# A change to a kernel

A Trainium2 kernel in raw Bass. Each change is traced through the code before it is run; then its result is given, and at the end why.

## The inputs

From the reference program:

~~~python
kernel_name = 'mk_adaln_ffn_d1_seqx_r4_4272a4'
~~~

The reference program's inputs, by name, type and shape:

~~~text
x: float32 [128, 64, 1024]
cond_128: float32 [128, 128]
L0_cond_W0: float32 [128, 128]
L0_cond_b0: float32 [128]
L0_cond_W1: float32 [128, 128]
L0_cond_b1: float32 [128]
L0_cond_W2: float32 [128, 8]
L0_cond_b2: float32 [8]
L0_cond_weight: float32 [8, 64, 64, 1]
L0_cond_bias_k: float32 [8, 64]
L0_ffn_router_weight: float32 [64, 1024]
L0_ffn_router_bias: float32 [64]
L0_ffn_expert_bias: float32 [64, 1024]
~~~

## The kernel

This version passes the check below. Lines that stand in the diff are not repeated here, as marked.

~~~python
# ... lines 1 to 7 stand in the diff
AX = mybir.AxisListType
P = 128
Q = 32
B, C, H = 128, 64, 1024
K = 8
NE = 64
TOP = 8
D = 128
PAIR = P // C
# ... lines 17 to 53 stand in the diff
        logit_bias = sb("logit_bias", [P, GT, NE])
        logits = sb("logits", [P, GT, NE])
        shifted = sb("shifted", [P, GT, NE])
# ... lines 57 to 79 stand in the diff
        own_slice = sb("own_slice", [P, OS])
        cond_sb = sb("cond_sb", [B, D])
        condT_sb = sb("condT_sb", [D, B])
        w0_sb, w1_sb, w2_sb = sb("w0_sb", [D, D]), sb("w1_sb", [D, D]), sb("w2_sb", [D, K])
        b0_sb, b1_sb, b2_sb = sb("b0_sb", [D, 1]), sb("b1_sb", [D, 1]), sb("b2_sb", [B, K])
        h1T_sb, h2T_sb = sb("h1T_sb", [D, B]), sb("h2T_sb", [D, B])
        att_logits, att_shifted, att_exp = sb("att_logits", [B, K]), sb("att_shifted", [B, K]), sb("att_exp", [B, K])
        att_max, att_total, att_inv = sb("att_max", [B, 1]), sb("att_total", [B, 1]), sb("att_inv", [B, 1])
        att_wide = sb("att_wide", [B, PAIR, K, OS])
        att_diag = sb("att_diag", [P, OS, NJ])
# ... lines 90 to 100 stand in the diff
        router_loaded = sem("router_loaded")
        experts_loaded = sem("experts_loaded")
        x_loaded = [sem(f"x_loaded{s}") for s in range(SLOTS)]
# ... lines 104 to 160 stand in the diff
            sp.dma_start(w1_sb[:], w1).then_inc(net_loaded[1], 16)
            sp.dma_start(b1_sb[:], b1.unsqueeze(1)).then_inc(net_loaded[1], 16)
            sp.dma_start(w2_sb[:], w2).then_inc(net_loaded[2], 16)
            sp.dma_start(b2_sb[:], b2.partition_broadcast(B)).then_inc(net_loaded[2], 16)
# ... lines 165 to 207 stand in the diff
            pool.wait_ge(consts_set, 1)
            pool.affine_select(out=ident[:], in_=ident[:], compare_op=ALU.not_equal, fill=1.0, base=0,
                               pattern=[[-1, P]], channel_multiplier=1).then_inc(consts_set, 1)
            pool.memset(ones[:], 1.0).then_inc(consts_set, 1)
            pool.wait_ge(zeros_set, 1)
            for p in range(PAIR):
                rows = slice(C * p, C * p + C)
                pool.dma_start(w_rows[rows, :, p, :], w_koi.rearrange("k (s g) i -> (k s) g i", g=GS)).then_inc(mats_loaded, 16)
                pool.dma_start(bias_rows[rows, p, :],
                               bias_k.unsqueeze(1).to_broadcast([K, OS, C])).then_inc(mats_loaded, 16)
            pool.wait_ge(r_sum_kept, 1)
            pool.wait_ge(router_loaded, 32)
            pool.wait_ge(ab_kept, 1)
# ... lines 221 to 292 stand in the diff
            nc.scalar.activation(condT_sb[:], condT_ps, ACT.Copy).then_inc(net_act, 1)
            act.wait_ge(net_loaded[0], 48)
            act.wait_ge(net_pe, 2)
            nc.scalar.activation(h1T_sb[:], h1_ps, ACT.Gelu, bias=b0_sb[:, 0:1]).then_inc(net_act, 1)
            act.wait_ge(net_loaded[1], 32)
            act.wait_ge(net_pe, 3)
            nc.scalar.activation(h2T_sb[:], h2_ps, ACT.Gelu, bias=b1_sb[:, 0:1]).then_inc(net_act, 1)
# ... lines 300 to 334 stand in the diff
                last = nc.vector.memset(w_rows[rows, :, 1 - p, :], 0.0)
            last.then_inc(zeros_set, 1)
            nc.vector.memset(z_sb[:, GT, :], 0.0).then_inc(zeros_set, 1)
# ... lines 338 to 343 stand in the diff
            dve.wait_ge(net_dve, 1)
            nc.vector.tensor_reduce(att_max[:], att_logits[:], AX.X, ALU.max).then_inc(net_dve, 1)
            dve.wait_ge(net_dve, 2)
            nc.vector.tensor_scalar(att_shifted[:], att_logits[:], att_max[:, 0:1], None, ALU.subtract).then_inc(net_dve, 1)
            dve.wait_ge(net_act, 4)
            nc.vector.tensor_reduce(att_total[:], att_exp[:], AX.X, ALU.add).then_inc(net_dve, 1)
            dve.wait_ge(net_dve, 4)
            nc.vector.reciprocal(att_inv[:], att_total[:]).then_inc(net_dve, 1)
            dve.wait_ge(net_dve, 5)
# ... lines 353 to 359 stand in the diff
                mine = attT_ps[rows].rearrange("r (j p) -> r p j", p=PAIR)[:, p, :]
# ... lines 361 to 390 stand in the diff
                nc.vector.tensor_reduce(row_max[:], logits[:], AX.X, ALU.max).then_inc(chain, 1)
# ... lines 392 to 400 stand in the diff
                last.then_inc(chain, 1)
                step(4)
                nc.vector.tensor_reduce(sums[:, 1, :], top8[:], AX.X, ALU.add).then_inc(chain, 1)
                for k in range(GT):
                    last = nc.vector.match_replace(rest[:, k, :], top8[:, k, :], expd[:, k, :], 0.0)
                last.then_inc(chain, 1)
                step(5)
                nc.vector.reciprocal(inv_sums[:], sums[:]).then_inc(chain, 1)
# ... lines 409 to 503 stand in the diff
            pe.wait_ge(net_act, 1)
            nc.tensor.matmul(h1_ps, w0_sb[:], condT_sb[:], start=True, stop=True).then_inc(net_pe, 1)
            pe.wait_ge(net_loaded[1], 32)
            pe.wait_ge(net_act, 2)
            nc.tensor.matmul(h2_ps, w1_sb[:], h1T_sb[:], start=True, stop=True).then_inc(net_pe, 1)
# ... lines 509 to 553 stand in the diff
def kernel(**inputs):
    import numpy as _np
    import concourse.bacc as _bacc
    from concourse import mybir as _mybir
    from concourse.bass_utils import run_bass_kernel_spmd as _run
    nc = _bacc.Bacc("TRN2", target_bir_lowering=False, num_devices=1)
    arrays, args = {}, []
    for name in _INS:
        a = _np.ascontiguousarray(inputs[name])
        arrays[f"in_{name}_dram"] = a
        args.append(nc.dram_tensor(f"in_{name}_dram", a.shape, _mybir.dt.from_np(a.dtype), kind="ExternalInput").ap())
    for i, (shape, dtype) in enumerate(_OUTS):
        dt = _mybir.dt.from_np(_np.dtype(dtype))
        args.append(nc.dram_tensor(f"out_{i}_dram", shape, dt, kind="ExternalOutput").ap())
    adaln_ffn_kernel(nc, *args)
    r = _run(nc, [arrays], core_ids=[0])
    got = tuple(r.results[0][f"out_{i}_dram"] for i in range(len(_OUTS)))
    return got[0]
~~~

## The check

Each version is built for the chip and then run in the instruction-level simulator with its race detector on. The run must end, and the outputs must be finite and agree with the reference within bounds. A version can fail by a data race, a semaphore race, a deadlock, NaN or inf, wrong values, a read of memory that it has not written, or a refusal by the build. The simulator fills memory that was never written with NaN and refuses most reads of bytes that still belong to an earlier tile.

## Change 1, to the kernel above

~~~diff
--- before.py
+++ after.py
@@ -1,7 +1,6 @@
 import concourse.bass as bass
 from concourse import mybir
 from contextlib import ExitStack
-import itertools
 FP32 = mybir.dt.float32
 ALU = mybir.AluOpType
 ACT = mybir.ActivationFunctionType
@@ -17,37 +16,31 @@
 NJ = B // PAIR
 GT = 4
 NG = NJ // GT
-TILE = P * H
 HC = H // P
 BANK = 512
 HH = H // BANK
-UNITS = GT * HH
 CU = BANK // P
 OS = 8
 GS = C // OS
-SLOTS = 2 * GT
-STEADY = 4
+SLOTS = 4 * GT
 LN = 96
-AHEAD = 2
 STEPS = 10
 def adaln_ffn_kernel(nc, x, cond, w0, b0, w1, b1, w2, b2, weight, bias_k, router, router_bias, expert_bias, out):
     x_tiles = x.rearrange("b c h -> (b c) h").rearrange("(j p) h -> j p h", p=P)
-    x_flat, out_flat = x.rearrange("b c h -> (b c h)"), out.rearrange("b c h -> (b c h)")
+    out_tiles = out.rearrange("b c h -> (b c) h").rearrange("(j p) h -> j p h", p=P)
     w_koi = weight.rearrange("k o i u -> k o (i u)")
-    def tile_at(flat, start):
-        return flat[bass.ds(start, TILE)].rearrange("(p h) -> p h", p=P)
     ctx = ExitStack()
     with ctx:
         def sb(name, shape):
             return ctx.enter_context(nc.sbuf_tensor(name, shape, FP32))
-        def bank(name):
-            return ctx.enter_context(nc.psum_tensor(name, [P, BANK], FP32))
+        def banks(name, n=1):
+            return ctx.enter_context(nc.psum_tensor(name, [P, n * BANK], FP32))
         def sem(name):
             return ctx.enter_context(nc.semaphore(name))
         x_sb = sb("x_sb", [P, SLOTS, H])
-        xe_sb = sb("xe_sb", [P, GT, PAIR, H])
         xT_sb = sb("xT_sb", [P, HC, GT * P])
         out_sb = sb("out_sb", [P, GT, H])
+        experts_sb = sb("experts_sb", [P, H])
         zT_sb = sb("zT_sb", [P, PAIR * P])
         z_sb = sb("z_sb", [P, GT + 1, NE])
         at_blocks = sb("at_blocks", [P, GT, P])
@@ -57,23 +50,23 @@
         expd = sb("expd", [P, GT, NE])
         rest = sb("rest", [P, GT, NE])
         kept = sb("kept", [P, GT, NE])
+        shares = sb("shares", [P, GT, NE])
         row_max = sb("row_max", [P, GT])
         top8 = sb("top8", [P, GT, TOP])
         sums = sb("sums", [P, 2, GT])
         inv_sums = sb("inv_sums", [P, 2, GT])
+        w_inv = sb("w_inv", [P, GT])
         w_sum = sb("w_sum", [P, 2, GT])
         out_bias = sb("out_bias", [P, 2, GT])
-        w_inv_top = sb("w_inv_top", [C, GT, PAIR])
-        diagonals = sb("diagonals", [C, GT, PAIR, C])
-        shares = sb("shares", [P, GT, NE])
-        mixT_sb = sb("mixT_sb", [P, 2, GT, P])
+        sharesT = sb("sharesT", [P, 2, GT, C])
+        aT_own = sb("aT_own", [P, 2, GT, C])
         aT_all = sb("aT_all", [P, NJ, C])
-        aT_top = sb("aT_top", [C, NJ, PAIR, C])
         ab_all = sb("ab_all", [P, NJ])
         rT_sb = sb("rT_sb", [P, HC, NE])
         r_sum = sb("r_sum", [P, NE])
         rb_sb = sb("rb_sb", [P, NE])
         ident = sb("ident", [P, P])
+        ident_pair = sb("ident_pair", [P, C])
         ones = sb("ones", [P, P])
         act_warm = sb("act_warm", [P, 1])
         own_half = sb("own_half", [P, PAIR])
@@ -90,11 +83,12 @@
         router_sb = sb("router_sb", [NE, H])
         w_rows = sb("w_rows", [P, GS, PAIR, C])
         bias_rows = sb("bias_rows", [P, PAIR, C])
-        xT_ps = [bank("xT_ps0"), bank("xT_ps1")]
-        out_ps = [bank("out_ps0"), bank("out_ps1")]
-        zT_ps, z_ps, logit_ps, net_ps = bank("zT_ps"), bank("z_ps"), bank("logit_ps"), bank("net_ps")
+        xT_ps = [banks("xT_ps0"), banks("xT_ps1")]
+        out_ps = [banks("out_ps0", HH), banks("out_ps1", HH)]
+        z_ps = banks("z_ps")
+        logit_ps = banks("logit_ps")
+        net_ps = xT_ps[1]
         condT_ps, h1_ps, h2_ps, att_ps = net_ps[:, 0:B], net_ps[:, B:2 * B], net_ps[:, 2 * B:3 * B], net_ps[:, 3 * B:3 * B + K]
-        rT_ps, r_sum_ps = z_ps[:, 0:HC * NE], z_ps[:, 0:HC * NE]
         attT_ps, ab_ps = logit_ps[:, 0:B], logit_ps[:, B:B + NJ]
         net_loaded = [sem(f"net_loaded{layer}") for layer in range(3)]
         mats_loaded = sem("mats_loaded")
@@ -104,57 +98,31 @@
         stored = [sem(f"stored{k}") for k in range(GT)]
         consts_set = sem("consts_set")
         zeros_set = sem("zeros_set")
-        net_pe = sem("net_pe")
-        net_act = sem("net_act")
-        net_dve = sem("net_dve")
+        net_pe, net_act, net_dve = sem("net_pe"), sem("net_act"), sem("net_dve")
         rT_done, rT_kept = sem("rT_done"), sem("rT_kept")
         r_sum_done, r_sum_kept = sem("r_sum_done"), sem("r_sum_kept")
         dve_consts = sem("dve_consts")
         ab_done, ab_kept = sem("ab_done"), sem("ab_kept")
         aT_done = sem("aT_done")
         aT_kept_act, aT_kept_dve = sem("aT_kept_act"), sem("aT_kept_dve")
-        aT_top_ready = sem("aT_top_ready")
         xT_done, xT_kept = sem("xT_done"), sem("xT_kept")
         zT_done, zT_kept = sem("zT_done"), sem("zT_kept")
         z_done, z_kept = sem("z_done"), sem("z_kept")
         logits_done = sem("logits_done")
         blocks_ready, logit_bias_ready = sem("blocks_ready"), sem("logit_bias_ready")
+        logit_bias_scaled = sem("logit_bias_scaled")
         shifted_ready, exp_ready = sem("shifted_ready"), sem("exp_ready")
         out_bias_ready = sem("out_bias_ready")
-        w_inv_ready, diagonals_ready = sem("w_inv_ready"), sem("diagonals_ready")
-        mixT_ready = sem("mixT_ready")
+        mix_ready = sem("mix_ready")
         chain = sem("chain")
-        logit_bias_scaled = sem("logit_bias_scaled")
-        xe_ready = sem("xe_ready")
-        out_done = sem("out_done")
-        out_kept = sem("out_kept")
-        def iterations(eng, body, first=1, last=NG):
-            for g in range(first, STEADY):
-                body(g, g % 2)
-            with eng.Fori(0, (last - STEADY) // 2) as n:
-                for parity in range(2):
-                    body(2 * n + (STEADY + parity), parity, n)
-            for g in range(last, NG + 2):
-                body(g, g % 2)
-        def loads(g, parity, n, older=0):
-            return (g - older) // 2 + 1 if n is None else n + STEADY // 2 + 1 - (older if parity == 0 else 0)
-        def stages(g, n):
-            return (True, True, True) if n is not None else (g < NG, 1 <= g <= NG, 2 <= g)
-        def xT_bank(g, u, n=None):
-            if n is None and g == 1:
-                return (xT_ps + out_ps)[u % 4], 2 if u < 2 else 4
-            return xT_ps[u % 2], 2
-        def out_bank(g, u, n=None):
-            if n is None and g >= NG:
-                return (out_ps + xT_ps)[u % 4], 2 if g == NG and u < 2 else 4
-            return out_ps[u % 2], 2
+        out_begun, out_done, out_kept = sem("out_begun"), sem("out_done"), sem("out_kept")
         def aT_slice(s):
             return aT_all[:].rearrange("p j (a s) -> p a j s", s=GS)[:, :, :, s]
         block = ctx.enter_context(nc.Block())
         @block.sync
         def _(sp):
-            def load_x(s):
-                sp.dma_start(x_sb[:, s, :], x_tiles[s]).then_inc(x_loaded[s], 16)
+            def load_x(j):
+                sp.dma_start(x_sb[:, j % SLOTS, :], x_tiles[j]).then_inc(x_loaded[j % SLOTS], 16)
             sp.dma_start(cond_sb[:], cond).then_inc(net_loaded[0], 16)
             sp.dma_start(w0_sb[:], w0).then_inc(net_loaded[0], 16)
             sp.dma_start(b0_sb[:], b0.unsqueeze(1)).then_inc(net_loaded[0], 16)
@@ -165,43 +133,20 @@
             load_x(0)
             sp.dma_start(router_sb[:], router).then_inc(router_loaded, 16)
             sp.dma_start(rb_sb[:], router_bias.partition_broadcast(P)).then_inc(router_loaded, 16)
-            for s in range(1, SLOTS):
-                load_x(s)
+            for j in range(1, 2 * GT):
+                load_x(j)
+            for p in range(PAIR):
+                sp.dma_start(experts_sb[C * p:C * p + C, :], expert_bias).then_inc(experts_loaded, 16)
+            for j in range(2 * GT, SLOTS):
+                load_x(j)
+            for j in range(NJ):
+                if j + SLOTS < NJ:
+                    sp.wait_ge(out_done, j + 1)
+                    load_x(j + SLOTS)
+                sp.wait_ge(out_kept, j + 1)
+                sp.dma_start(out_tiles[j], out_sb[:, j % GT, :]).then_inc(stored[j % GT], 16)
             for k in range(GT):
-                for p in range(PAIR):
-                    sp.dma_start(xe_sb[C:P, k, p, :], expert_bias).then_inc(experts_loaded, 16)
-            names = itertools.count()
-            def early(value):
-                register = sp.alloc_register(f"early{next(names)}")
-                sp.reg_mov(register, value)
-                return sp.snap(register, min_val=0, max_val=UNITS * NG)
-            def body(g, parity, n=None):
-                transposing, _, putting_out = stages(g, n)
-                load_at = [GT * TILE * (g + 1) + TILE * k for k in range(GT)]
-                store_at = [GT * TILE * (g - 2) + TILE * k for k in range(GT)]
-                slot_free = [GT * (g - 1) + k + 1 for k in range(GT)]
-                kept = [UNITS * (g - 2) + HH * (k + 1) for k in range(GT)]
-                if n is not None:
-                    kept = [early(v) for v in kept]
-                for k in range(GT):
-                    if n is not None or (transposing and 1 <= g <= NG - 2):
-                        s = (1 - parity) * GT + k
-                        sp.wait_ge(xe_ready, slot_free[k])
-                        if n is None and g == 1:
-                            sp.wait_ge(xT_done, HH * (k + 1))
-                        sp.dma_start(x_sb[:, s, :], tile_at(x_flat, load_at[k])).then_inc(x_loaded[s], 16)
-                    if putting_out:
-                        if n is None and g == NG + 1 and k == GT - 1:
-                            halves = tile_at(out_flat, store_at[k]).rearrange("p (h n) -> h p n", h=HH)
-                            for h in range(HH):
-                                sp.wait_ge(out_kept, kept[k] - HH + h + 1)
-                                sp.dma_start(halves[h], out_sb[:, k, BANK * h:BANK * h + BANK]).then_inc(stored[k], 16)
-                            continue
-                        sp.wait_ge(out_kept, kept[k])
-                        sp.dma_start(tile_at(out_flat, store_at[k]), out_sb[:, k, :]).then_inc(stored[k], 16)
-            iterations(sp, body, last=NG - 2)
-            for k in range(GT):
-                sp.wait_ge(stored[k], 16 * (NG + (HH - 1 if k == GT - 1 else 0)))
+                sp.wait_ge(stored[k], 16 * NG)
         @block.gpsimd
         def _(pool):
             pool.memset(ident[:], 0.0).then_inc(consts_set, 1)
@@ -221,72 +166,47 @@
             pool.wait_ge(aT_kept_act, GS // 2)
             pool.wait_ge(aT_kept_dve, GS // 2)
             pool.wait_ge(dve_consts, 2)
-            def body(g, parity, n=None):
-                _, routing, _ = stages(g, n)
-                if not routing:
-                    return
-                q = g - 1
-                if n is not None or q >= 1:
-                    pool.wait_ge(logits_done, q)
+            for g in range(NG):
+                tiles = slice(GT * g, GT * g + GT)
+                if g >= 1:
+                    pool.wait_ge(logits_done, g)
                 pool.tensor_tensor(at_blocks[:].rearrange("p k (a c) -> p k a c", a=PAIR),
-                                   aT_all[:, bass.ds(GT * q, GT), :].unsqueeze(2).to_broadcast([P, GT, PAIR, C]),
+                                   aT_all[:, tiles, :].unsqueeze(2).to_broadcast([P, GT, PAIR, C]),
                                    own_half[:].unsqueeze(1).unsqueeze(3).to_broadcast([P, GT, PAIR, C]),
                                    ALU.mult).then_inc(blocks_ready, 1)
-                if n is not None or q >= 1:
-                    pool.wait_ge(shifted_ready, q)
-                pool.tensor_tensor(logit_bias[:], ab_all[:, bass.ds(GT * q, GT)].unsqueeze(2).to_broadcast([P, GT, NE]),
+                if g >= 1:
+                    pool.wait_ge(shifted_ready, g)
+                pool.tensor_tensor(logit_bias[:], ab_all[:, tiles].unsqueeze(2).to_broadcast([P, GT, NE]),
                                    r_sum[:].unsqueeze(1).to_broadcast([P, GT, NE]), ALU.mult).then_inc(logit_bias_scaled, 1)
-                pool.wait_ge(logit_bias_scaled, q + 1)
+                pool.wait_ge(logit_bias_scaled, g + 1)
                 pool.tensor_tensor(logit_bias[:], logit_bias[:], rb_sb[:].unsqueeze(1).to_broadcast([P, GT, NE]),
                                    ALU.add).then_inc(logit_bias_ready, 1)
-                pool.wait_ge(w_inv_ready, q + 1)
-                if n is not None or q >= 1:
-                    pool.wait_ge(mixT_ready, q)
-                pool.tensor_tensor(diagonals[:].rearrange("i k a o -> i (k a) o"),
-                                   ident[0:C, 0:C].unsqueeze(1).to_broadcast([C, GT * PAIR, C]),
-                                   w_inv_top[:].rearrange("i k a -> i (k a)").unsqueeze(2).to_broadcast([C, GT * PAIR, C]),
-                                   ALU.mult).then_inc(diagonals_ready, 1)
-            iterations(pool, body)
         @block.scalar
         def _(act):
-            def keep_xT(g, u, n=None):
-                act.wait_ge(xT_done, UNITS * g + u + 1)
-                k, h = u // HH, u % HH
-                nc.scalar.activation(xT_sb[:, CU * h:CU * h + CU, P * k:P * k + P],
-                                     xT_bank(g, u, n)[0][:].rearrange("p (c t) -> p c t", c=CU), ACT.Copy).then_inc(xT_kept, 1)
-            def keep_out(g, parity, u, n):
-                q, k, h = g - 2, u // HH, u % HH
-                if h == 0 and (n is not None or q >= 1):
-                    act.wait_ge(stored[k], 16 * q)
-                if u == 0:
-                    act.wait_ge(out_bias_ready, q + 1)
-                act.wait_ge(out_done, UNITS * q + u + 1)
-                nc.scalar.activation(out_sb[:, k, BANK * h:BANK * h + BANK], out_bank(g, u, n)[0][:], ACT.Identity,
-                                     bias=out_bias[:, parity, k:k + 1], scale=w_sum[:, parity, k:k + 1]).then_inc(out_kept, 1)
+            def keep_xT(j):
+                for h in range(HH):
+                    act.wait_ge(xT_done, HH * j + h + 1)
+                    nc.scalar.activation(xT_sb[:, CU * h:CU * h + CU, P * (j % GT):P * (j % GT) + P],
+                                         xT_ps[h][:].rearrange("p (c t) -> p c t", c=CU), ACT.Copy).then_inc(xT_kept, 1)
+            def keep_out(j):
+                g, k = j // GT, j % GT
+                if g >= 1:
+                    act.wait_ge(stored[k], 16 * g)
+                if k == 0:
+                    act.wait_ge(out_bias_ready, g + 1)
+                act.wait_ge(out_done, j + 1)
+                nc.scalar.activation(out_sb[:, k, :], out_ps[j % 2][:], ACT.Identity,
+                                     bias=out_bias[:, g % 2, k:k + 1], scale=w_sum[:, g % 2, k:k + 1]).then_inc(out_kept, 1)
             def keep_z(g):
-                act.wait_ge(z_done, g)
+                act.wait_ge(z_done, g + 1)
                 nc.scalar.activation(z_sb[:, 0:GT, :], z_ps[:, 0:GT * NE].rearrange("p (m e) -> p m e", m=GT),
                                      ACT.Copy).then_inc(z_kept, 1)
             def keep_zT(g):
-                act.wait_ge(zT_done, g)
-                nc.scalar.activation(zT_sb[:], zT_ps[:, 0:PAIR * P], ACT.Copy).then_inc(zT_kept, 1)
+                act.wait_ge(zT_done, g + 1)
+                nc.scalar.activation(zT_sb[:], z_ps[:, 0:PAIR * P], ACT.Copy).then_inc(zT_kept, 1)
             def exponentials(g):
-                act.wait_ge(shifted_ready, g)
+                act.wait_ge(shifted_ready, g + 1)
                 nc.scalar.activation(expd[:], shifted[:], ACT.Exp).then_inc(exp_ready, 1)
-            def body(g, parity, n=None):
-                transposing, routing, putting_out = stages(g, n)
-                ahead = AHEAD if n is None and g == 2 else 0
-                if routing and not ahead:
-                    keep_zT(g)
-                for u in range(UNITS + 1):
-                    if transposing and ahead <= u < UNITS:
-                        keep_xT(g, u, n)
-                    if routing and u == 1:
-                        keep_z(g)
-                    if putting_out and u >= 1:
-                        keep_out(g, parity, u - 1, n)
-                    if routing and u == 2:
-                        exponentials(g)
             act.wait_ge(consts_set, 3)
             nc.scalar.activation(act_warm[:], ones[:, 0:1], ACT.Gelu)
             act.wait_ge(net_pe, 1)
@@ -300,35 +220,28 @@
             nc.scalar.activation(act_warm[:], ones[:, 0:1], ACT.Exp)
             act.wait_ge(net_dve, 3)
             nc.scalar.activation(att_exp[:], att_shifted[:], ACT.Exp).then_inc(net_act, 1)
-            for u in range(0, 2 * HH):
-                keep_xT(0, u)
-            for s in range(GS):
-                if s % 2 == 0:
-                    act.wait_ge(aT_done, s + 1)
-                    nc.scalar.activation(aT_slice(s), out_ps[0][:].rearrange("p (a j) -> p a j", a=OS),
-                                         ACT.Copy).then_inc(aT_kept_act, 1)
-                if s + 2 * HH < UNITS:
-                    keep_xT(0, s + 2 * HH)
-            keep_zT(1)
-            for u in range(UNITS):
-                keep_xT(1, u)
-                if u == 1:
-                    keep_z(1)
-            exponentials(1)
-            keep_zT(2)
-            for u in range(AHEAD):
-                keep_xT(2, u)
-            iterations(act, body, first=2)
+            keep_xT(0)
+            keep_xT(1)
+            for s in range(0, GS, 2):
+                act.wait_ge(aT_done, s + 1)
+                nc.scalar.activation(aT_slice(s), out_ps[s // 2 % 2][:, 0:BANK].rearrange("p (a j) -> p a j", a=OS),
+                                     ACT.Copy).then_inc(aT_kept_act, 1)
+            keep_xT(2)
+            keep_xT(3)
+            for g in range(1, NG + 2):
+                if g <= NG:
+                    keep_zT(g - 1)
+                for k in range(GT):
+                    if g < NG:
+                        keep_xT(GT * g + k)
+                    if g <= NG and k == 0:
+                        keep_z(g - 1)
+                    if g >= 2:
+                        keep_out(GT * (g - 2) + k)
+                    if g <= NG and k == 1:
+                        exponentials(g - 1)
         @block.vector
         def _(dve):
-            def copy_x(q, parity, k, x_loads):
-                s = parity * GT + k
-                dve.wait_ge(x_loaded[s], 16 * x_loads)
-                if type(q) is not int or q >= 1:
-                    dve.wait_ge(out_done, UNITS * (q - 1) + HH * (k + 1))
-                for p in range(PAIR):
-                    last = nc.vector.tensor_copy(xe_sb[0:C, k, p, :], x_sb[C * p:C * p + C, s, :])
-                last.then_inc(xe_ready, 1)
             for p in range(PAIR):
                 rows = slice(C * p, C * p + C)
                 nc.vector.memset(bias_rows[rows, 1 - p, :], 0.0)
@@ -338,6 +251,7 @@
             dve.wait_ge(consts_set, 2)
             nc.vector.tensor_reduce(own_slice[:], ident[:].rearrange("p (q s) -> p s q", s=OS), AX.X, ALU.add).then_inc(dve_consts, 1)
             nc.vector.tensor_reduce(own_half[:], ident[:].rearrange("p (a c) -> p a c", a=PAIR), AX.X, ALU.add).then_inc(dve_consts, 1)
+            nc.vector.tensor_reduce(ident_pair[:], ident[:].rearrange("p (a c) -> p c a", a=PAIR), AX.X, ALU.add).then_inc(dve_consts, 1)
             dve.wait_ge(net_loaded[2], 32)
             dve.wait_ge(net_pe, 4)
             nc.vector.tensor_tensor(att_logits[:], att_ps, b2_sb[:], ALU.add).then_inc(net_dve, 1)
@@ -353,7 +267,7 @@
             nc.vector.tensor_scalar(att_wide[:].rearrange("b p k s -> b p (k s)").rearrange("b p (k s) -> b p k s", k=K),
                                     att_exp[:].unsqueeze(1).unsqueeze(3).to_broadcast([B, PAIR, K, OS]),
                                     att_inv[:, 0:1], None, ALU.mult).then_inc(net_dve, 1)
-            dve.wait_ge(dve_consts, 1)
+            dve.wait_ge(dve_consts, 3)
             dve.wait_ge(net_pe, 5)
             for p in range(PAIR):
                 rows = slice(C * p, C * p + C)
@@ -361,30 +275,24 @@
                 nc.vector.tensor_tensor(att_diag[rows], mine.unsqueeze(1).to_broadcast([C, OS, NJ]),
                                         own_slice[rows].unsqueeze(2).to_broadcast([C, OS, NJ]), ALU.mult).then_inc(net_dve, 1)
             dve.wait_ge(rT_done, 1)
-            nc.vector.tensor_copy(rT_sb[:], rT_ps.rearrange("p (c e) -> p c e", c=HC)).then_inc(rT_kept, 1)
+            nc.vector.tensor_copy(rT_sb[:], z_ps[:].rearrange("p (c e) -> p c e", c=HC)).then_inc(rT_kept, 1)
             dve.wait_ge(ab_done, 1)
             nc.vector.tensor_copy(ab_all[:], ab_ps).then_inc(ab_kept, 1)
             for s in range(1, GS, 2):
                 dve.wait_ge(aT_done, s + 1)
-                nc.vector.tensor_copy(aT_slice(s), out_ps[1][:].rearrange("p (a j) -> p a j", a=OS)).then_inc(aT_kept_dve, 1)
-                copy_x(0, 0, s // 2, 1)
+                nc.vector.tensor_copy(aT_slice(s), out_ps[s // 2 % 2][:, BANK:2 * BANK].rearrange("p (a j) -> p a j", a=OS)).then_inc(aT_kept_dve, 1)
             dve.wait_ge(r_sum_done, 1)
-            nc.vector.tensor_reduce(r_sum[:], r_sum_ps.rearrange("p (c e) -> p e c", c=HC), AX.X, ALU.add).then_inc(r_sum_kept, 1)
+            nc.vector.tensor_reduce(r_sum[:], z_ps[:].rearrange("p (c e) -> p e c", c=HC), AX.X, ALU.add).then_inc(r_sum_kept, 1)
             dve.wait_ge(aT_kept_act, GS // 2)
             dve.wait_ge(aT_kept_dve, GS // 2)
-            for p in range(PAIR):
-                nc.vector.tensor_copy(aT_top[:, :, p, :], aT_all[C * p:C * p + C]).then_inc(aT_top_ready, 1)
-            dve.wait_ge(aT_top_ready, PAIR)
             dve.wait_ge(ab_kept, 1)
-            def body(g, parity, n=None):
-                transposing, routing, putting_out = stages(g, n)
-                if not routing:
-                    return
-                q, q_parity, q_loads = g - 1, 1 - parity, loads(g, parity, n, older=1)
+            for g in range(NG):
+                parity = g % 2
+                tiles = slice(GT * g, GT * g + GT)
                 def step(m):
-                    dve.wait_ge(chain, STEPS * q + m)
-                dve.wait_ge(logit_bias_ready, q + 1)
-                dve.wait_ge(logits_done, q + 1)
+                    dve.wait_ge(chain, STEPS * g + m)
+                dve.wait_ge(logit_bias_ready, g + 1)
+                dve.wait_ge(logits_done, g + 1)
                 nc.vector.tensor_tensor(logits[:], logit_ps[:].rearrange("p (k n) -> p k n", k=GT)[:, :, 0:NE],
                                         logit_bias[:], ALU.add).then_inc(chain, 1)
                 step(1)
@@ -392,9 +300,7 @@
                 step(2)
                 nc.vector.tensor_tensor(shifted[:], logits[:], row_max[:].unsqueeze(2).to_broadcast([P, GT, NE]),
                                         ALU.subtract).then_inc(shifted_ready, 1)
-                if putting_out:
-                    copy_x(q, q_parity, 0, q_loads)
-                dve.wait_ge(exp_ready, q + 1)
+                dve.wait_ge(exp_ready, g + 1)
                 nc.vector.tensor_reduce(sums[:, 0, :], expd[:], AX.X, ALU.add).then_inc(chain, 1)
                 for k in range(GT):
                     last = nc.vector.max(top8[:, k, :], expd[:, k, :])
@@ -409,95 +315,84 @@
                 step(6)
                 nc.vector.tensor_tensor(kept[:], expd[:], rest[:], ALU.subtract).then_inc(chain, 1)
                 step(7)
-                for p in range(PAIR):
-                    rows = slice(C * p, C * p + C)
-                    last = nc.vector.tensor_tensor(w_inv_top[:, :, p], sums[rows, 0, :], inv_sums[rows, 1, :], ALU.mult)
-                last.then_inc(w_inv_ready, 1)
-                nc.vector.tensor_tensor(w_sum[:, q_parity, :], sums[:, 1, :], inv_sums[:, 0, :], ALU.mult).then_inc(chain, 1)
+                nc.vector.tensor_tensor(w_inv[:], sums[:, 0, :], inv_sums[:, 1, :], ALU.mult)
+                nc.vector.tensor_tensor(w_sum[:, parity, :], sums[:, 1, :], inv_sums[:, 0, :], ALU.mult).then_inc(chain, 1)
                 step(8)
                 nc.vector.tensor_tensor(shares[:], kept[:], inv_sums[:, 1, :].unsqueeze(2).to_broadcast([P, GT, NE]),
                                         ALU.mult).then_inc(chain, 1)
                 step(9)
-                nc.vector.tensor_tensor(out_bias[:, q_parity, :], w_sum[:, q_parity, :], ab_all[:, bass.ds(GT * q, GT)],
+                nc.vector.tensor_tensor(out_bias[:, parity, :], w_sum[:, parity, :], ab_all[:, tiles],
                                         ALU.mult).then_inc(out_bias_ready, 1)
-                early = range(1, GT - 1) if transposing and putting_out else range(0)
-                late = range(GT - 1 if transposing else 1, GT) if putting_out else range(0)
-                for k in early:
-                    copy_x(q, q_parity, k, q_loads)
+                if g >= 2:
+                    dve.wait_ge(out_done, GT * (g - 1))
+                for k in range(GT):
+                    last = nc.vector.scalar_tensor_tensor(aT_own[:, parity, k, :], ident_pair[:], w_inv[:, k:k + 1],
+                                                          aT_all[:, GT * g + k, :], ALU.mult, ALU.add)
                 step(10)
                 for row in range(0, P, Q):
                     for col in range(0, NE, Q):
-                        nc.vector.transpose(mixT_sb[C + col:C + col + Q, q_parity, :, row:row + Q],
-                                            shares[row:row + Q, :, col:col + Q])
-                dve.wait_ge(diagonals_ready, q + 1)
-                nc.vector.tensor_tensor(mixT_sb[0:C, q_parity].rearrange("i k r -> i (k r)"),
-                                        aT_top[:, bass.ds(GT * q, GT), :, :].rearrange("i k a o -> i (k a o)"),
-                                        diagonals[:].rearrange("i k a o -> i (k a o)"), ALU.add).then_inc(mixT_ready, 1)
-                for k in late:
-                    copy_x(q, q_parity, k, q_loads)
-            iterations(dve, body)
+                        half = C if row < C else 0
+                        last = nc.vector.transpose(sharesT[half + col:half + col + Q, parity, :, row % C:row % C + Q],
+                                                   shares[row:row + Q, :, col:col + Q])
+                last.then_inc(mix_ready, 1)
         @block.tensor
         def _(pe):
-            def transpose_x(g, parity, u, x_loads, n=None):
-                k, h = u // HH, u % HH
-                if h == 0:
-                    pe.wait_ge(x_loaded[parity * GT + k], 16 * x_loads)
-                to, back = xT_bank(g, u, n)
-                if n is not None or UNITS * g + u >= back:
-                    pe.wait_ge(xT_kept, UNITS * g + u - back + 1)
-                for c in range(CU):
-                    last = nc.tensor.transpose(to[:, P * c:P * c + P],
-                                               x_sb[:, parity * GT + k, P * (CU * h + c):P * (CU * h + c + 1)], ident[:])
-                last.then_inc(xT_done, 1)
+            def transpose_x(j):
+                pe.wait_ge(x_loaded[j % SLOTS], 16 * (j // SLOTS + 1))
+                for h in range(HH):
+                    if j >= 1:
+                        pe.wait_ge(xT_kept, HH * (j - 1) + h + 1)
+                    for c in range(CU):
+                        last = nc.tensor.transpose(xT_ps[h][:, P * c:P * c + P],
+                                                   x_sb[:, j % SLOTS, P * (CU * h + c):P * (CU * h + c + 1)], ident[:])
+                    last.then_inc(xT_done, 1)
             def make_zT(g):
-                pe.wait_ge(xT_kept, UNITS * g + UNITS)
+                pe.wait_ge(xT_kept, HH * GT * (g + 1))
+                if g >= 1:
+                    pe.wait_ge(z_kept, g)
                 for c in range(HC):
                     for s in range(2):
-                        last = nc.tensor.matmul(zT_ps[NE * s:NE * s + NE, 0:PAIR * P], rT_sb[:, c, :],
+                        last = nc.tensor.matmul(z_ps[NE * s:NE * s + NE, 0:PAIR * P], rT_sb[:, c, :],
                                                 xT_sb[:, c, PAIR * P * s:PAIR * P * (s + 1)], start=(c == 0), stop=(c == HC - 1))
                 last.then_inc(zT_done, 1)
             def make_z(g):
-                pe.wait_ge(zT_kept, g)
+                pe.wait_ge(zT_kept, g + 1)
                 for m in range(2):
                     last = nc.tensor.transpose(z_ps[:, P * m:P * m + P], zT_sb[:, P * m:P * m + P], ident[:])
                 last.then_inc(z_done, 1)
             def make_logits(g):
-                pe.wait_ge(blocks_ready, g)
-                pe.wait_ge(z_kept, g)
+                pe.wait_ge(blocks_ready, g + 1)
+                pe.wait_ge(z_kept, g + 1)
+                if g >= 1:
+                    pe.wait_ge(shifted_ready, g)
                 columns = z_sb[:].rearrange("p m e -> p (m e)")
                 for k in range(GT):
                     m = 2 * (k % 2) + k // 2
                     last = nc.tensor.matmul(logit_ps[:, P * k:P * k + LN], at_blocks[:, k, :],
                                             columns[:, NE * m:NE * m + LN], start=True, stop=True)
                 last.then_inc(logits_done, 1)
-            def make_out(g, parity, u, n):
-                q, k, h = g - 2, u // HH, u % HH
-                if u == 0:
-                    pe.wait_ge(mixT_ready, q + 1)
-                if h == 0:
-                    pe.wait_ge(xe_ready, GT * q + k + 1)
-                to, back = out_bank(g, u, n)
-                if n is not None or UNITS * q + u >= back:
-                    pe.wait_ge(out_kept, UNITS * q + u - back + 1)
-                for p in range(PAIR):
-                    last = nc.tensor.matmul(to[C * p:C * p + C, :], mixT_sb[:, parity, k, C * p:C * p + C],
-                                            xe_sb[:, k, p, BANK * h:BANK * h + BANK], start=True, stop=True)
-                last.then_inc(out_done, 1)
-            def body(g, parity, n=None):
-                transposing, routing, putting_out = stages(g, n)
-                x_loads = loads(g, parity, n)
-                ahead = AHEAD if n is None and g == 2 else 0
-                for u in range(UNITS + 1):
-                    if transposing and ahead <= u < UNITS:
-                        transpose_x(g, parity, u, x_loads, n)
-                    if routing and u == 1:
-                        make_z(g)
-                    if routing and u == (2 if transposing else 1):
-                        make_logits(g)
-                    if putting_out and u >= 1:
-                        make_out(g, parity, u - 1, n)
-                if transposing:
-                    make_zT(g)
+            def out_turn(j, turn):
+                g, k, s = j // GT, j % GT, j % SLOTS
+                parity = g % 2
+                if turn == 0:
+                    if k == 0:
+                        pe.wait_ge(mix_ready, g + 1)
+                    if j >= 2:
+                        pe.wait_ge(out_kept, j - 1)
+                else:
+                    pe.wait_ge(out_begun, j + 1)
+                first, last = turn == 0, turn == 1
+                low, high = slice(0, C), slice(C, P)
+                to_a, to_b = slice(BANK * turn, BANK * turn + BANK), slice(BANK - BANK * turn, 2 * BANK - BANK * turn)
+                nc.tensor.matmul(out_ps[j % 2][low, to_a], aT_own[low, parity, k, :], x_sb[low, s, to_a],
+                                 start=first, stop=last)
+                nc.tensor.matmul(out_ps[j % 2][low, to_b], sharesT[high, parity, k, :], experts_sb[high, to_b],
+                                 start=first, stop=last)
+                nc.tensor.matmul(out_ps[j % 2][high, to_a], sharesT[low, parity, k, :], experts_sb[low, to_a],
+                                 start=first, stop=last)
+                done = nc.tensor.matmul(out_ps[j % 2][high, to_b], aT_own[high, parity, k, :], x_sb[high, s, to_b],
+                                        start=first, stop=last)
+                done.then_inc(out_done if last else out_begun, 1)
             pe.wait_ge(consts_set, 2)
             pe.wait_ge(net_loaded[0], 48)
             nc.tensor.transpose(condT_ps, cond_sb[:], ident[:]).then_inc(net_pe, 1)
@@ -509,45 +404,50 @@
             pe.wait_ge(net_loaded[2], 32)
             pe.wait_ge(net_act, 3)
             nc.tensor.matmul(att_ps, h2T_sb[:], w2_sb[:], start=True, stop=True).then_inc(net_pe, 1)
-            for u in range(0, HH):
-                transpose_x(0, 0, u, 1)
+            pe.wait_ge(net_dve, 1)
+            transpose_x(0)
             pe.wait_ge(net_dve, 6)
             nc.tensor.transpose(attT_ps, att_wide[:].rearrange("b p k s -> b (p k s)"), ident[:]).then_inc(net_pe, 1)
             pe.wait_ge(router_loaded, 32)
             for c in range(HC):
-                last = nc.tensor.transpose(rT_ps[:, NE * c:NE * c + NE], router_sb[:, P * c:P * c + P], ident[0:NE, 0:NE])
+                last = nc.tensor.transpose(z_ps[:, NE * c:NE * c + NE], router_sb[:, P * c:P * c + P], ident[0:NE, 0:NE])
             last.then_inc(rT_done, 1)
-            for u in range(HH, 2 * HH):
-                transpose_x(0, 0, u, 1)
+            transpose_x(1)
             pe.wait_ge(net_dve, 8)
             pe.wait_ge(mats_loaded, 16 * 2 * PAIR)
             nc.tensor.matmul(ab_ps, bias_rows[:].rearrange("p a o -> p (a o)"), att_diag[:, 0, :], start=True, stop=True).then_inc(ab_done, 1)
             for s in range(GS):
-                if s >= 2:
-                    pe.wait_ge((aT_kept_act, aT_kept_dve)[s % 2], s // 2)
-                nc.tensor.matmul(out_ps[s % 2][:], w_rows[:, s, :, :].rearrange("p a i -> p (a i)"),
+                if s >= 4:
+                    pe.wait_ge((aT_kept_act, aT_kept_dve)[s % 2], (s - 4) // 2 + 1)
+                nc.tensor.matmul(out_ps[s // 2 % 2][:, BANK * (s % 2):BANK * (s % 2) + BANK], w_rows[:, s, :, :].rearrange("p a i -> p (a i)"),
                                  att_diag[:].rearrange("p a j -> p (a j)"), start=True, stop=True).then_inc(aT_done, 1)
-                if s + 2 * HH < UNITS:
-                    transpose_x(0, 0, s + 2 * HH, 1)
+            transpose_x(2)
             pe.wait_ge(rT_kept, 1)
             pe.wait_ge(consts_set, 3)
-            nc.tensor.matmul(r_sum_ps, ones[:], rT_sb[:].rearrange("p c e -> p (c e)"), start=True, stop=True).then_inc(r_sum_done, 1)
+            nc.tensor.matmul(z_ps[:], ones[:], rT_sb[:].rearrange("p c e -> p (c e)"), start=True, stop=True).then_inc(r_sum_done, 1)
+            transpose_x(3)
+            pe.wait_ge(r_sum_kept, 1)
             make_zT(0)
-            pe.wait_ge(r_sum_kept, 1)
             pe.wait_ge(aT_kept_act, GS // 2)
             pe.wait_ge(aT_kept_dve, GS // 2)
+            pe.wait_ge(ab_kept, 1)
             pe.wait_ge(zeros_set, 2)
-            for u in range(UNITS):
-                transpose_x(1, 1, u, 1)
-                if u == 1:
-                    make_z(1)
-                if u == 3:
-                    make_logits(1)
-            make_zT(1)
-            for u in range(AHEAD):
-                transpose_x(2, 0, u, 2)
-            pe.wait_ge(experts_loaded, 16 * GT * PAIR)
-            iterations(pe, body, first=2)
+            pe.wait_ge(experts_loaded, 16 * PAIR)
+            for g in range(1, NG + 2):
+                for k in range(GT):
+                    if g < NG:
+                        transpose_x(GT * g + k)
+                    if g <= NG and k == 0:
+                        make_z(g - 1)
+                    if g <= NG and k == 1:
+                        make_logits(g - 1)
+                    if g >= 2:
+                        if GT * (g - 2) + k >= 1:
+                            out_turn(GT * (g - 2) + k - 1, 1)
+                        out_turn(GT * (g - 2) + k, 0)
+                if g < NG:
+                    make_zT(g)
+            out_turn(NJ - 1, 1)
 _INS = ['x', 'cond_128', 'L0_cond_W0', 'L0_cond_b0', 'L0_cond_W1', 'L0_cond_b1', 'L0_cond_W2', 'L0_cond_b2',
         'L0_cond_weight', 'L0_cond_bias_k', 'L0_ffn_router_weight', 'L0_ffn_router_bias', 'L0_ffn_expert_bias']
 _OUTS = [((B, C, H), 'float32')]
~~~

### Trace

1. The hunks, in order.
- Header: `SLOTS = 4 * GT` = 16, `STEADY` and `AHEAD` gone. `x_sb` grows to 16 slots. `xe_sb` goes and `experts_sb` comes.
- SBUF: `w_inv`, `sharesT`, `aT_own` and `ident_pair` replace `w_inv_top`, `diagonals`, `mixT_sb` and `aT_top`.
- PSUM: `out_ps` has two tensors of two banks, `net_ps = xT_ps[1]`, and `z_ps` also takes zT, rT and r_sum.
- Semaphores: `out_begun`, `mix_ready` new; `out_done` and `out_kept` count tiles.
- SP: loads by `j % SLOTS`, stores by `j % GT`.
- Pool: a plain loop, diagonals removed.
- ScalarE: `keep_xT(j)`, `keep_out(j)`, a loop over g.
- VectorE: `ident_pair`, `aT_own`, `sharesT`; x copies removed.
- TensorE: `out_turn(j, turn)`, a new loop, the second turn delayed by one tile.

2. Space. PSUM banks are 1+1+2+2+1+1 = 8, which fits. The largest SBUF tensors are `x_sb` 64 KiB, `xT_sb`, `out_sb` and `aT_all` 16 KiB each, with 4 KiB each for `experts_sb`, `router_sb` and `w_rows`. That is far under the usable 208 KiB.

3. Can `transpose_x(0)` spoil the network results in `xT_ps[1]`? ScalarE's reads of condT, h1 and h2 are covered by `pe.wait_ge(net_act, 3)`. The read of `att_ps` raises `net_dve` to 1, and `pe.wait_ge(net_dve, 1)` stands before `transpose_x(0)`. Closed.

4. `z_ps` as shared bank. rT is read before `rT_kept`, then r_sum is written; `r_sum_kept` precedes `make_zT(0)`. `make_z(g)` waits for `zT_kept` g+1, and `make_zT(g)` for `z_kept` g. Each write follows the read of the old contents. The two halves of zT use different quadrants, so their `start` flags do not clear each other's bits.

5. Setup of aT. s = 0,1,2,3 use four distinct banks. s = 4 waits for `aT_kept_act` 1 (s = 0) and s = 7 for `aT_kept_dve` 2 (s = 3). Even s is read by ScalarE in columns 0:512, odd s by VectorE in 512:1024. The banks match.

6. Values of the mix. For token rows below 64, `half = C`, so their shares land in `sharesT[high]`, which is multiplied with `experts_sb[high]` into `out_ps[low]`. Rows 64 and up land in `sharesT[low]`. `ident_pair[p, c]` is 1 where p % 64 = c, so `aT_own` adds `w_inv` on the diagonal, with i = o. This agrees with the removed diagonals. `w_inv` has no increment of its own, but `w_sum` follows it on VectorE's strict FIFO, and `step(9)` waits for `w_sum` as the ninth chain increment. `ident_pair` is covered by `dve.wait_ge(dve_consts, 3)`.

7. Could two row tiles write one PSUM bank together? The Trainium skill's PSUM page warns against this. Turn 0: row-low matmuls go to columns 0:512 and row-high matmuls to 512:1024, so two banks. Turn 1 swaps them after `pe.wait_ge(out_begun, j + 1)`. Turn 1 of j-1 and turn 0 of j use different `out_ps` tensors. The flags also fit: each bank half gets one `start=True` and then one accumulating matmul. Closed.

8. Reuse of parity buffers. At g = 2 `dve.wait_ge(out_done, 4)` asks for tiles 0 to 3 before `aT_own[.., 0]` and then `sharesT[.., 0]` are overwritten. `w_sum[.., 0]` at g = 2 comes after `exp_ready` 3, which ScalarE raises after all of group 0's `keep_out`. The slots of `x_sb` wait for `out_done` j+1, after the transposes and both turns. All ordered.

9. Do ScalarE and TensorE agree on order now that turn 1 is late by one tile? At g = 1 neither puts out. ScalarE does `keep_zT(0)`, `keep_xT(4)`, `keep_z(0)`, `keep_xT(5)`, `exponentials(0)`, `keep_xT(6)`, `keep_xT(7)`; TensorE does transposes, `make_z(0)`, `make_logits(0)`, `make_zT(1)`. That runs through.

10. g = 2. ScalarE: `keep_zT(1)` raises `zT_kept` to 2. At k = 0, `keep_xT(8)`, `keep_z(1)`, `keep_out(0)`, which waits for `out_done` 1. TensorE at k = 0: `transpose_x(8)`, `make_z(1)`, `out_turn(0, 0)`; at k = 1: `transpose_x(9)` (`xT_kept` 18 at most, given by `keep_xT(8)`), `make_logits(1)`, `out_turn(0, 1)` gives `out_done` 1. ScalarE proceeds. k = 1 and k = 2 go likewise: `out_turn(2, 1)` at TensorE's k = 3 gives `out_done` 3.

11. ScalarE at g = 2, k = 3: `keep_xT(11)`, then `keep_out(3)` with `act.wait_ge(out_done, j + 1)`, that is 4. TensorE at k = 3 ends with `out_turn(3, 0)`, which raises only `out_begun`. `make_zT(2)` then waits for `xT_kept` 24 (given by `keep_xT(11)`) and `z_kept` 2 (given), so it runs.

12. TensorE at g = 3, k = 0: `transpose_x(12)` waits for `xT_kept` 23 and 24, which are met. Next is `make_z(g - 1)`, that is `make_z(2)`, with `pe.wait_ge(zT_kept, g + 1)` = 3. Only after it comes `out_turn(GT * (g - 2) + k - 1, 1)` = `out_turn(3, 1)`, the increment of `out_done` to 4.

13. Who raises `zT_kept` to 3? Only `keep_zT(2)`, at the head of ScalarE's g = 3, behind `keep_out(3)` in the same stream. `keep_out(3)` needs `out_done` 4, hence `out_turn(3, 1)`, hence `make_z(2)`, hence `keep_zT(2)`. The circle closes. `out_done` has one increment per turn 1, and no other line raises either semaphore.

14. Can the other engines break it? VectorE at g = 2 needs `logits_done` 3, from `make_logits(2)`, behind `make_z(2)`. SP waits for `out_kept` 4. Pool waits on `logits_done` or `shifted_ready`. None writes `zT_kept` or `out_done`. TensorE's matmul order cannot be rescued by its reorder window, which pulls only LDWEIGHTS ahead.

15. Forecast: no race or bad operand was found before this point. The stop at the change from group 2 to 3 depends on no timing: ScalarE stands at `out_done` 4 with the value 3, TensorE at `zT_kept` 3 with the value 2. A deadlock is expected on every schedule.

Verdict before the run: it deadlocks (chance of passing: 3 in 100).

### Result

The version deadlocked.

~~~text
DeadlockException: Deadlock detected!
simulate(): machine quiescent with 54 timeline(s) still parked — deadlock:
  core 0 I-1132: parked on SemWait { wait: SyncWait { sync_type: semaphore, id: 147, ant_name: Some("logits_done"), wait_mode: sem_ge_imm, wait_value: Some(3), wait_reg: None }, receive_overhead_ns: 7 }
  core 0 I-2043: parked on SemWait { wait: SyncWait { sync_type: semaphore, id: 144, ant_name: Some("zT_kept"), wait_mode: sem_ge_imm, wait_value: Some(3), wait_reg: None }, receive_overhead_ns: 29 }
[cut]
~~~

## Trying a fix

Steps 11 to 13 found it: `zT_kept` 3 is TensorE's wait in `make_z(2)`. `logits_done` 3 fits VectorE at g = 2 or Pool at g = 3; ScalarE's `out_done` wait is not in the cut text. `out_turn(3, 1)` must precede `make_z(2)`; its only wait is on TensorE's own `out_begun`.

~~~diff
--- before.py
+++ after.py
@@ -438,4 +438,6 @@
                     if g < NG:
                         transpose_x(GT * g + k)
+                    if g >= 2 and GT * (g - 2) + k >= 1:
+                        out_turn(GT * (g - 2) + k - 1, 1)
                     if g <= NG and k == 0:
                         make_z(g - 1)
@@ -443,6 +445,4 @@
                         make_logits(g - 1)
                     if g >= 2:
-                        if GT * (g - 2) + k >= 1:
-                            out_turn(GT * (g - 2) + k - 1, 1)
                         out_turn(GT * (g - 2) + k, 0)
                 if g < NG:
~~~

`transpose_x(12)` needs only `keep_xT(11)`, ahead of `keep_out(3)`. Then `out_turn(3, 1)` gives `out_done` 4, ScalarE reaches `keep_zT(2)`, and `make_z(2)` runs. Later groups repeat this, and the last turn after the loop has no foreign wait before it. Counts, banks and the order of turns stay. The remaining risk is a race or value fault in groups the deadlock kept from running; none shows in the slot, parity and bank waits. Chance of passing: 90 in 100.

The patched version passed the check.

The run confirms that the cycle is gone and that no fault showed in the later groups; it was not run on a chip. The patch cures the fault. It gives up the work of `make_z` and `make_logits` between a tile's two turns; the cycle needs only the move at k = 0, not at k = 1. The forecast's "needs only `keep_xT(11)`" is false: `transpose_x(12)` also waits for `x_loaded[12]`, raised by an early load. "No foreign wait before it" is true of the last turn only from the end of `out_turn(NJ - 1, 0)` on: that turn itself waits for `out_kept` 62, which ScalarE gives without the last turn. The forecast's "must precede" is too strict as well: by the printed code, `keep_zT(2)` moved ahead of `keep_out(3)` on ScalarE would also open this circle.

## Why change 1 failed

The rule comes from the code: each stream meets its waits in order, so an increment that another engine needs must not stand behind a wait which that engine satisfies only later in its own stream. In the earlier kernel, `range(UNITS + 1)` finished every `make_out` of a group within its own body, so no output crossed the group boundary.

A chip would hang too (not run): the Trainium skill's page on debugging hangs lists unsatisfiable semaphore waits as a cause.

The trace in hindsight. The forecast of the trace was right. Steps 11 to 13 decided it, and the message confirms the `zT_kept` wait.

One step has a false detail. Step 14 says "SP waits for `out_kept` 4". At j = 3, 3 + 16 = 19 is below 64, so SP first meets `sp.wait_ge(out_done, j + 1)`, also 4, and stands there. The conclusion of step 14 holds, because SP raises neither semaphore of the cycle.

The passing run of the patched version found no fault in the bank split of step 7 or the parity reuse of step 8 in the simulator; it settles neither for a chip.

To carry over. When a change makes one engine's producing step trail by a tile across a loop boundary, write out both engines' streams at that boundary and check that the consumer's wait does not stand ahead of an increment the producer needs first.
